# A change to a kernel

A Trainium2 kernel in raw Bass. Each change is traced through the code before it is run; then its result is given, and at the end why.

## The inputs

From the reference program:

~~~python
kernel_name = 'mk_flamingo_gated_d4_seqx_r8_8bc4fb'
~~~

The reference program's inputs, by name, type and shape:

~~~text
x: float32 [16, 128, 256]
ctx_2048: float32 [16, 128, 256]
g_xattn: float32 [4]
g_ffn: float32 [4]
L0_xattn_ssm_kernel: float32 [16, 256]
L0_xattn_D: float32 [16]
L0_ffn_router_w: float32 [64, 256]
L0_ffn_gate_up_proj: float32 [64, 128, 256]
L0_ffn_down_proj: float32 [64, 256, 64]
L0_ffn_shared_gate_w: float32 [64, 256]
L0_ffn_shared_up_w: float32 [64, 256]
L0_ffn_shared_down_w: float32 [256, 64]
L0_ffn_shared_expert_gate_w: float32 [1, 256]
L1_xattn_Wq: float32 [256, 256]
L1_xattn_Wk: float32 [256, 256]
L1_xattn_Wv: float32 [256, 256]
L1_ffn_router_w: float32 [256, 8]
L1_ffn_w1: float32 [8, 256, 1024]
L1_ffn_w2: float32 [8, 512, 256]
L1_ffn_w_gate: float32 [256, 1024]
L1_ffn_w_up: float32 [256, 1024]
L1_ffn_w_down: float32 [1024, 256]
L2_xattn_Wq: float32 [256, 256]
L2_xattn_bq: float32 [256]
L2_xattn_Wkv: float32 [256, 512]
L2_xattn_bkv: float32 [512]
L2_xattn_Wp: float32 [256, 256]
L2_xattn_bp: float32 [256]
L2_ffn_W1: float32 [1024, 256]
L2_ffn_b1: float32 [1024]
L2_ffn_W2: float32 [256, 1024]
L2_ffn_b2: float32 [256]
L2_ffn_s_act1: float32 [1]
L2_ffn_s_act2: float32 [1]
L3_ffn_w1: float32 [1024, 256]
L3_ffn_w2: float32 [256, 1024]
~~~

## The kernel

This version passes the check below. Parts that the changes do not touch are left out, as marked.

~~~python
from contextlib import ExitStack, contextmanager
import numpy as np
import concourse.bass as bass
from concourse import mybir
F32 = mybir.dt.float32
F16 = mybir.dt.float16
BF16 = mybir.dt.bfloat16
ALU = mybir.AluOpType
ACT = mybir.ActivationFunctionType
AXX = mybir.AxisListType.X
P = 128
NB = 16
D = 256
KT = D // P
T = NB * P
# ... lines 16 to 19 left out
    sh = Shared()
    def sb(n, shape, dt=F32):
        return ctx.enter_context(nc.sbuf_tensor(n, shape, dt))
    sh.X = sb("X", [P, NB, D])
    sh.H = sb("H", [P, NB, D])
    sh.gates = sb("gates", [P, 8])
    graw = sb("graw", [P, 8])
    sh.eps = sb("eps", [P, 1])
    sh.ident = sb("ident", [P, P])
    sh.ident16 = sb("ident16", [P, P], BF16)
    sh.identh = sb("identh", [P, P], F16)
# ... lines 31 to 35 left out
        def _(sp):
            sp.dma_start(graw[:, 0:4], g_xattn.partition_broadcast(P)).then_inc(s_load, 16)
            sp.dma_start(graw[:, 4:8], g_ffn.partition_broadcast(P)).then_inc(s_load, 16)
        @block.gpsimd
        def _(pool):
            nc.gpsimd.memset(sh.eps[:, :], EPS).then_inc(s_set, 1)
            nc.gpsimd.memset(sh.ident[:, :], 0.0).then_inc(s_set, 1)
            pool.wait_ge(s_set, 2)
            nc.gpsimd.affine_select(out=sh.ident[:, :], in_=sh.ident[:, :], compare_op=ALU.not_equal, fill=1.0,
                                    base=0, pattern=[[-1, P]], channel_multiplier=1).then_inc(s_ident, 1)
        @block.vector
        def _(dve):
            dve.wait_ge(s_ident, 1)
            nc.vector.tensor_copy(sh.ident16[:, :], sh.ident[:, :])
            nc.vector.tensor_copy(sh.identh[:, :], sh.ident[:, :])
    sh.graw = graw
# ... lines 52 to 58 left out
        self.nc, self.sh = nc, sh
# ... lines 60 to 92 left out
    def whole(self, eng):
        eng.wait_ge(self.s_norm, NB)
def long_convolution(nc, sh, x, ctx_flip, ctxT_flip, ssm_pad, ssm_D):
    NH, HD = 16, 8
# ... lines 97 to 102 left out
    Q = 4
# ... lines 104 to 109 left out
        def sb(n, shape, dt=F32):
            return ctx.enter_context(nc.sbuf_tensor("conv_" + n, shape, dt))
        def sem(n):
            return nc.alloc_semaphore(name="conv_" + n)
# ... lines 114 to 130 left out
        gate = sh.gates[:, 0:1]
        S = ctx.enter_context(nc.psum_tensor("conv_S", [P, NS, HG, 512], F32))
        Y = ctx.enter_context(nc.psum_tensor("conv_Y", [P, 2, 512], F32))
# ... lines 134 to 141 left out
        def scaled(k):
            g = k % NG
            h = g % 2 * CG + g // 2
            return toep[:, h:h + NP * 2 + 1:NP * 2, :]
# ... lines 146 to 237 left out
                def low(c):
                    pool.wait_ge(s_khi, c + 1)
                    nc.gpsimd.tensor_tensor(parts[:, 3, quarter(c), :], kf[:, quarter(c), :], parts[:, 2, quarter(c), :],
                                            ALU.subtract).then_inc(s_klo, 1)
# ... lines 242 to 268 left out
                def low(c):
                    dve.wait_ge(s_qhi, c + 1)
                    nc.vector.tensor_tensor(parts[:, 1, quarter(c), :], sh.H[:, quarter(c), :], parts[:, 0, quarter(c), :],
                                            ALU.subtract).then_inc(s_qlo, 1)
# ... lines 273 to 277 left out
                def output(b):
                    dve.wait_ge(s_Y, (b + 1) * NP)
                    nc.vector.scalar_tensor_tensor(out=sh.X[:, b, :], in0=Y[:, b % 2, 0:D], scalar=gate,
                                                   in1=sh.X[:, b, :], op0=ALU.mult, op1=ALU.add).then_inc(s_res, 1)
# ... lines 282 to 350 left out
    PAIRS = NB // 2
    def __init__(self, nc, ctx, sh, name, norm=None):
        self.nc, self.sh, self.norm = nc, sh, norm
        self.s_hi, self.s_lo, self.s_T, self.s_even, self.s_odd = (
            nc.alloc_semaphore(name=f"{name}_{n}") for n in ("hi", "lo", "T", "even", "odd"))
        self.parts = ctx.enter_context(nc.sbuf_tensor(name + "_parts", [P, 2, 2, 2, D], F16))
        self.TP = ctx.enter_context(nc.psum_tensor(name + "_TP", [P, 2, 2, 8 * P], F16))
# ... lines 358 to 366 left out
    def target(self, p, par):
        return self.sh.hT[:, :, :, bass.ds((p * 2 + par) * P, P)]
    def transposes(self, slot, par):
        return self.TP[:, slot, par, 0:2 * KT * P].rearrange("p (a k c) -> p a k c", a=2, k=KT)
    def vector(self, dve):
        nc, sh = self.nc, self.sh
# ... lines 373 to 388 left out
        nc, sh = self.nc, self.sh
# ... lines 390 to 420 left out
    def whole(self, eng):
        eng.wait_ge(self.s_even, self.PAIRS + 2)
        eng.wait_ge(self.s_odd, self.PAIRS + 2)
class NormTransposed:
    Q = 4
    QUARTERS = NB // Q
    PAIRS = NB // 2
    BANKS = 4
    def __init__(self, nc, ctx, sh, name):
        self.nc, self.sh = nc, sh
        self.s_stats, self.s_mv, self.s_std, self.s_rstd, self.s_shift, self.s_norm, self.s_T, self.s_hi, self.s_lo = (
            nc.alloc_semaphore(name=f"{name}_{x}") for x in ("stats", "mv", "std", "rstd", "shift", "norm", "T", "hi", "lo"))
# ... lines 433 to 435 left out
        self.TP = ctx.enter_context(nc.psum_tensor(name + "_TP", [P, self.BANKS, 2, KT, P], F32))
    def quarter(self, c):
        return slice(c * self.Q, (c + 1) * self.Q)
    def target(self, part, p):
        return self.sh.hT[:, part, :, p * 2 * P:(p + 1) * 2 * P].rearrange("p k (t c) -> p k t c", t=2)
    def turned(self, p):
        return self.TP[:, p % self.BANKS, :, :, :].rearrange("p t k c -> p k t c")
    def vector(self, dve):
        nc, sh = self.nc, self.sh
# ... lines 445 to 457 left out
        def low(p):
            dve.wait_ge(self.s_hi, p + 1)
            nc.vector.tensor_tensor(self.target(1, p), self.turned(p), self.target(0, p), ALU.subtract).then_inc(self.s_lo, 1)
# ... lines 461 to 471 left out
        nc, sh = self.nc, self.sh
# ... lines 473 to 510 left out
    def whole(self, eng):
        eng.wait_ge(self.s_lo, self.PAIRS)
# ... lines 513 to 515 left out
        def _(sp):
            for step in steps:
                step.sync(sp)
        @block.scalar
        def _(act):
            for step in steps:
                step.scalar(act)
        @block.vector
        def _(dve):
            for step in steps:
                step.vector(dve)
        @block.tensor
        def _(pe):
            for step in steps:
                step.tensor(pe)
PRODUCTS = ((0, 0), (0, 1), (1, 0))
# ... lines 532 to 540 left out
        self.nc, self.sh, self.m, self.w = nc, sh, m, w
        self.n = m.tiles // m.chunk
        self.s_load = [nc.alloc_semaphore(name=f"{name}_load{i}") for i in range(self.n)]
        self.s_hi, self.s_lo = (nc.alloc_semaphore(name=f"{name}_{x}") for x in ("hi", "lo"))
        sh.W = ctx.enter_context(nc.sbuf_tensor(name, [P, m.tiles + 2 * m.chunk, 2, TW], F16))
# ... lines 546 to 572 left out
TAKEN = -3.0e38
# ... lines 574 to 578 left out
        def sb(n, shape, dt=F32):
            return ctx.enter_context(nc.sbuf_tensor(f"{name}_{n}", shape, dt))
        def sem(n):
            return nc.alloc_semaphore(name=f"{name}_{n}")
# ... lines 583 to 592 left out
        inv = sb("inv", [P, NB])
# ... lines 594 to 599 left out
        s_load, s_hi, s_lo, s_L, s_d, s_e, s_comb, s_CT, s_ct, s_out, s_Lc = map(sem, (
            "load", "hi", "lo", "L", "chain", "exp", "comb", "CT", "ct", "out", "Lc"))
        with nc.Block() as block:
            @block.sync
            def _(sp):
                sp.dma_start(rw[:, :, :], router).then_inc(s_load, 16)
                load.sync(sp)
                load.landed(sp)
                sp.wait_ge(s_ct, 1)
                sp.dma_start(weights_T, combT[:, :]).then_inc(s_out, 16)
                sp.wait_ge(s_out, 16)
# ... lines 611 to 681 left out
def experts(nc, sh, m, load, weights_T, gate, name):
# ... lines 683 to 686 left out
    with ExitStack() as ctx:
        def sb(n, shape, dt=F32):
            return ctx.enter_context(nc.sbuf_tensor(f"{name}_{n}", shape, dt))
# ... lines 690 to 698 left out
        U = ctx.enter_context(nc.psum_tensor(name + "_U", [P, 2, CT], F32))
        O = ctx.enter_context(nc.psum_tensor(name + "_O", [P, CT // P, D], F32))
        s_wb, s_G, s_U, s_sg, s_t1, s_a, s_hi, s_lo, s_O = map(sems2, ("wb", "G", "U", "sg", "t1", "a", "hi", "lo", "O"))
        s_res = nc.alloc_semaphore(name=name + "_res")
        s_zero = nc.alloc_semaphore(name=name + "_zero")
# ... lines 704 to 723 left out
            def _(sp):
                def step(c, f, u, n):
                    sp.wait_ge(s_t1[u], n + 1)
                    for half in range(2):
                        src = weights_T[bass.ds(f * 2 + half, 1), bass.ds(c * CT, CT)].to_broadcast([P // 2, CT])
                        sp.dma_start(wb[half * 64:half * 64 + 64, u, :], src).then_inc(s_wb[u], 16)
                with sp.Fori(0, NC) as c:
                    steps(sp, c, lambda f, u, n: step(c, f, u, n))
# ... lines 732 to 771 left out
                def output(c):
                    u = (NF - 1) % 2
                    dve.wait_ge(s_O[u], (c + 1) * uses[u] + 1)
                    xs = sh.X[:, bass.ds(c * (CT // P), CT // P), :]
                    nc.vector.scalar_tensor_tensor(out=xs, in0=O[:, :, :], scalar=gate, in1=xs, op0=ALU.mult,
                                                   op1=ALU.add).then_inc(s_res, 1)
# ... lines 778 to 828 left out
class LoadSplit:
    def __init__(self, nc, ctx, items, name):
        self.nc, self.items = nc, items
        self.s_load = [nc.alloc_semaphore(name=f"{name}_load{i}") for i in range(len(items))]
        self.s_hi = nc.alloc_semaphore(name=name + "_hi")
        self.stages = [ctx.enter_context(nc.sbuf_tensor(f"{name}_stage{i}", [P, src.shape[1]], F32)) for i, (_, src) in enumerate(items)]
    def sync(self, sp):
        for s_load, stage, (_, src) in zip(self.s_load, self.stages, self.items):
            sp.dma_start(stage[:, :], src).then_inc(s_load, 16)
    def scalar(self, act):
        for s_load, stage, (dst, _) in zip(self.s_load, self.stages, self.items):
# ... lines 840 to 842 left out
        for i, (stage, (dst, _)) in enumerate(zip(self.stages, self.items)):
# ... lines 844 to 847 left out
def rms_attention(nc, sh, ctxT, weights, gate, clear):
    NH, HD = 32, 8
# ... lines 850 to 852 left out
    HALF = NG // 2
    NR = 4
# ... lines 855 to 857 left out
    RING = 3
    with ExitStack() as ctx:
        def sb(n, shape, dt=F32, where=ctx):
            return where.enter_context(nc.sbuf_tensor("rms_" + n, shape, dt))
        def sem(n):
            return nc.alloc_semaphore(name="rms_" + n)
# ... lines 864 to 869 left out
        s_n, s_hi, s_lo, s_vx, s_zero = map(sem, ("n", "hi", "lo", "vx", "zero"))
# ... lines 871 to 900 left out
                    def _(sp):
                        sp.dma_start(fq[:, :, :].rearrange("p k n -> p (k n)"), weights["q"]).then_inc(s_fq, 16)
                        sp.dma_start(fkv[:, :, :].rearrange("p k n -> p (k n)"), weights["kv"]).then_inc(s_fkv, 16)
                        src = ctxT.rearrange("p (k n) -> p k n", k=KT)
                        for c in range(QUARTERS):
                            sp.dma_start(fc[:, :, c * CQ:(c + 1) * CQ], src[:, :, c * CQ:(c + 1) * CQ]).then_inc(s_fc[c], 16)
# ... lines 907 to 916 left out
                    def _(act):
                        turned.scalar(act)
                    @block.vector
                    def _(dve):
                        turned.vector(dve)
                    @block.tensor
                    def _(pe):
                        turned.tensor(pe)
# ... lines 925 to 930 left out
                def _(sp):
                    n = clear.shape[0] // P
                    sp.wait_ge(s_zero, 1)
                    for i in range(n):
                        sp.dma_start(clear[i * P:(i + 1) * P, :], nothing[:, :]).then_inc(s_clear, 16)
                    sp.wait_ge(s_clear, 16 * n)
# ... lines 937 to 1016 left out
        E = sb("E", [P, NR, 2, HALF, P])
        oT = sb("oT", [P, 2, HALF, P])
        inv = sb("inv", [P, 2, NH // 2])
        on = sb("on", [P, 2, NH // 2, HD])
        TT = ctx.enter_context(nc.psum_tensor("rms_TT", [P, NG, P], F16))
        S = ctx.enter_context(nc.psum_tensor("rms_S", [P, 2, 2, HALF, P], F32))
        O = ctx.enter_context(nc.psum_tensor("rms_O", [P, 2, HALF, P], F32))
        B = ctx.enter_context(nc.psum_tensor("rms_B", [P, HALF, GH, SLOT], F32))
        s_TQ, s_TK, s_qT, s_kT, s_S, s_E, s_O, s_oT, s_B, s_inv, s_on, s_res = map(sem, (
            "TQ", "TK", "qT", "kT", "S", "E", "O", "oT", "B", "inv", "on", "res"))
# ... lines 1027 to 1029 left out
            def _(pool):
                for t in range(2, NB):
                    pool.wait_ge(s_TK, t - 1)
                    stacks(pool, t)
                    pool.wait_ge(s_O, 2 * (t - 1))
                    values_staged(t)
# ... lines 1036 to 1161 left out
SLOT_TILE = 256
SLOT_TILES = 2 * T // SLOT_TILE + 7
def sparse_mixture(nc, sh, w, router, xs_rows, ys_rows, gate, name):
    NE, NT, NS = 8, 40, 8
    CT = 512
# ... lines 1167 to 1170 left out
    with ExitStack() as ctx:
        def sb(n, shape, dt=F32):
            return ctx.enter_context(nc.sbuf_tensor(f"{name}_{n}", shape, dt))
        def sem(n):
            return nc.alloc_semaphore(name=f"{name}_{n}")
# ... lines 1176 to 1190 left out
        taken = sb("taken", [P, NB, NE])
        taken16 = sb("taken16", [P, NB, NE], F16)
        place = sb("place", [P, NB, NE])
        sums = sb("sums", [P, 8, NB])
# ... lines 1195 to 1198 left out
        before = sb("before", [P, NE, NE])
# ... lines 1200 to 1209 left out
        xs = sb("xs", [P, 3, 4, SLOT_TILE], F16)
        ys = sb("ys", [P, 2, 2, D])
        GU = ctx.enter_context(nc.psum_tensor(name + "_GU", [P, 4, 1024], F16))
        O = ctx.enter_context(nc.psum_tensor(name + "_O", [P, 4, D], F32))
# ... lines 1214 to 1223 left out
        s_G, s_U, s_sg, s_a, s_phi, s_plo, s_D, s_y, s_res, s_comb = map(sem, (
            "G", "U", "sg", "a", "phi", "plo", "D", "y", "res", "comb"))
# ... lines 1226 to 1240 left out
        with nc.Block() as block:
# ... lines 1242 to 1411 left out
                def output(c):
                    x = sh.X[:, 4 * c:4 * c + 4, :]
                    nc.vector.scalar_tensor_tensor(out=x, in0=O[:, :, :], scalar=gate, in1=x, op0=ALU.mult, op1=ALU.add).then_inc(s_res, 1)
                    dve.wait_ge(s_res, c + 1)
# ... lines 1416 to 1454 left out
            def _(pe):
# ... lines 1456 to 1472 left out
                def positions():
                    pe.wait_ge(s_M, 1)
                    pe.wait_ge(s_const, 3)
                    nc.tensor.matmul(CP[:, 0:NB * NE], tri[:, :], taken16[:, :, :].rearrange("p t e -> p (t e)"), start=True, stop=False,
                                     skip_group_check=True)
                    for t in range(NB):
                        n = NB - t
                        last = nc.tensor.matmul(CP[:, (t + 1) * NE:(NB + 1) * NE].rearrange("p (n e) -> p n e", e=NE), ones[:, :],
                                                taken16[:, t:t + 1, :].to_broadcast([P, n, NE]), start=False, stop=t == NB - 1,
                                                skip_group_check=True)
# ... lines 1483 to 1524 left out
                def down_dense(i):
# ... lines 1526 to 1530 left out
                    for sub in range(4):
                        for n, (xp, wp) in enumerate(PRODUCTS):
                            last = nc.tensor.matmul(O[:, sub, :], ap[:, i % 2, xp, sub * P:(sub + 1) * P], W[:, f, wp, 4 * P:TW],
                                                    start=f == 0 and n == 0 and sub % 2 == 0, stop=f == NS - 1 and n == 2,
                                                    skip_group_check=True)
                    return last
                def down_slots(i):
# ... lines 1538 to 1543 left out
                    for half in range(2):
                        f = owner_of[s] + (NS + 2 * pair + half)
                        for sub in range(2):
                            lo = half * SLOT_TILE + sub * P
                            for n, (xp, wp) in enumerate(PRODUCTS):
                                last = nc.tensor.matmul(O[:, s % 2 * 2 + sub, :], ap[:, i % 2, xp, lo:lo + P], W[:, bass.ds(f, 1), wp, 4 * P:TW],
                                                        start=pair == half == sub == n == 0, stop=pair == 1 and half == 1 and n == 2,
                                                        skip_group_check=True)
# ... lines 1552 to 1569 left out
class TokensTransposed:
    def __init__(self, nc, ctx, sh, name, ints, ready):
        self.nc, self.sh, self.ints, self.ready = nc, sh, ints, ready
        self.s_T, self.s_read = (nc.alloc_semaphore(name=f"{name}_{n}") for n in ("T", "read"))
        self.TP = ctx.enter_context(nc.psum_tensor(name + "_TP", [P, 2, 4, P], F32))
# ... lines 1575 to 1591 left out
class QuantisedWeights:
    F, NF = 1024, 8
    def __init__(self, nc, ctx, a):
        self.nc, self.a = nc, a
        def sb(n, shape, dt=F32):
            return ctx.enter_context(nc.sbuf_tensor("qf_" + n, shape, dt))
# ... lines 1598 to 1604 left out
    def prepare(self, ctx):
        nc = self.nc
        def sb(n, shape, dt=F32):
            return ctx.enter_context(nc.sbuf_tensor("qf_" + n, shape, dt))
# ... lines 1609 to 1611 left out
        self.s_load, self.s_am, self.s_amx, self.s_c, self.s_w = (
            nc.alloc_semaphore(name="qf_" + n) for n in ("load", "am", "amx", "wchain", "weights"))
# ... lines 1614 to 1661 left out
def quantised_attention(nc, sh, a, gate, next_weights, next_gate):
    NH, HD = 16, 16
# ... lines 1664 to 1667 left out
    with ExitStack() as ctx:
        def sb(n, shape, dt=F32, where=ctx):
            return where.enter_context(nc.sbuf_tensor("qa_" + n, shape, dt))
        def sem(n):
            return nc.alloc_semaphore(name="qa_" + n)
        qT = sb("qT", [P, NG, T], F16)
        kT = sb("kT", [P, NG, T], F16)
        V = sb("V", [P, NB, D], BF16)
        sq = sb("sq", [P, NB, NH])
        wp = sb("wp", [P, 2, KT * D], F16)
        Q, PAIRS = 4, NB // 2
        with ExitStack() as inner:
# ... lines 1680 to 1714 left out
            def target(part, p):
                return sh.hT[:, part, :, 2 * p * P:(2 * p + 2) * P]
            def turned(p):
                return HT[:, p % 2, :, :, :].rearrange("p k i q -> p k (i q)")
# ... lines 1719 to 1727 left out
            with nc.Block() as block:
# ... lines 1729 to 1778 left out
                def _(pe):
                    def project(p, which, parts, w, done):
# ... lines 1781 to 1802 left out
                    def values(n):
# ... lines 1804 to 1868 left out
                def _(act):
# ... lines 1870 to 1922 left out
                    nc.scalar.activation(wp[:, 0, :], wpf[:, :], ACT.Copy).then_inc(s_wphi, 1)
# ... lines 1924 to 1926 left out
                def _(dve):
                    chained = chain_on(dve, s_chain)
                    def statistics(c):
                        for t in range(c * Q, (c + 1) * Q):
                            nc.vector.bn_stats(stats[:, t, :], sh.X[:, t, :]).then_inc(s_stats, 1)
# ... lines 1932 to 1934 left out
                    def scales(c):
                        dve.wait_ge(s_std, c + 1)
                        nc.vector.reciprocal(rstd[:, quarter(c)], std[:, quarter(c)]).then_inc(s_rstd, 1)
# ... lines 1938 to 1940 left out
                    def low(p):
                        dve.wait_ge(s_hi, p + 1)
                        nc.vector.tensor_tensor(target(1, p), turned(p), target(0, p), ALU.subtract).then_inc(s_lo, 1)
                    def divided(p, scales_, inverse, floor, freed):
                        psum = by_head(QP[:, p % 2, :, :].rearrange("p i d -> p (i d)"))
                        flat, inv = of_pair(scales_, p), of_pair(inverse, p)
# ... lines 1947 to 1949 left out
                        nc.vector.tensor_tensor(by_head(Z[:, p % 3, :]), psum, inv.unsqueeze(2).to_broadcast(wide), ALU.mult).then_inc(freed, 1)
                        dve.wait_ge(freed, p + 1)
                    def keys(p):
# ... lines 1953 to 1959 left out
                        nc.vector.tensor_tensor(by_head(z), by_head(z), of_pair(sk, p).unsqueeze(2).to_broadcast(wide), ALU.mult).then_inc(s_kz, 1)
                    def queries(p):
# ... lines 1962 to 1966 left out
                        chained(nc.vector.tensor_scalar(z, z, MAGIC, MAGIC, ALU.add, ALU.subtract))
                        dve.wait_ge(s_Tk, p + 1)
                        nc.vector.tensor_scalar(slots(p, 0), by_head(z), 127.0, -127.0, ALU.min, ALU.max).then_inc(s_qi, 1)
                    def value_integers():
# ... lines 1971 to 1974 left out
                        chained(nc.vector.reciprocal(rsv[:, :], sv[:, :]))
                        for m in range(KT):
                            last = nc.vector.tensor_scalar(vT[:, m, :], vT[:, m, :], rsv[:, m:m + 1], MAGIC, ALU.mult, ALU.add)
# ... lines 1978 to 1988 left out
                    low(0)
                    next_weights.magnitudes(dve, 0)
                    low(1)
                    next_weights.magnitudes(dve, 1)
                    low(2)
                    dve.wait_ge(s_wp, 32)
                    nc.vector.tensor_scalar(bp[:, :], bp[:, :], gate, None, ALU.mult).then_inc(s_bp, 1)
                    low(3)
                    next_weights.scales(dve, next_gate)
                    low(4)
                    next_weights.divided(dve, 0)
                    next_weights.rounded(dve, 0)
                    low(5)
                    next_weights.integers(dve, 0)
                    next_weights.hidden_bias(dve)
                    low(6)
                    next_weights.output_bias(dve)
                    low(7)
                    value_integers()
                    for m in range(KT):
                        nc.vector.tensor_scalar(wpf[:, m * D:(m + 1) * D], wpf[:, m * D:(m + 1) * D], sv[:, m:m + 1], None, ALU.mult).then_inc(s_wps, 1)
                    for p in range(PAIRS):
                        queries(p)
                        if p == 3:
                            next_weights.divided(dve, 1)
                        if p == 4:
                            next_weights.rounded(dve, 1)
                        if p == 5:
                            next_weights.integers(dve, 1)
                    dve.wait_ge(s_wphi, 1)
                    nc.vector.tensor_tensor(wp[:, 1, :], wpf[:, :], wp[:, 0, :], ALU.subtract)
                    scales_ = sq[:, :, :].rearrange("p t h -> p (t h)")
                    nc.vector.tensor_scalar(scales_, scales_, float(HD) ** -0.5, None, ALU.mult)
        units = NB * NH
        pairs_of_units = units // 2
        RING = 4
        LAG = 8
        QW, BANKS = 512, 7
        mx = sb("mx", [P, RING])
# ... lines 2028 to 2039 stand in the diff
        def whole(k):
            return 2 * k, (0, 1, 2, 3), ((1, 2, 3, 4), (2, 3, 4, 5))[k % 2]
        def second_half(k):
# ... lines 2043 to 2049 stand in the diff
                    for u in range(units):
                        sp.wait_ge(s_E, u + 1)
                        if u >= RING:
                            sp.wait_ge(s_cast, u - RING + 1)
# ... lines 2054 to 2065 stand in the diff
                        u, parts, banks = a_pass
                        t, h = divmod(u, NH)
                        g, j = divmod(h, GH)
                        rows = slice(j * SLOT, (j + 1) * SLOT)
                        for i in chosen:
                            last = nc.tensor.matmul(S[:, banks[i], :], qT[rows, g, t * P:(t + 1) * P], kT[rows, g, parts[i] * QW:(parts[i] + 1) * QW],
                                                    start=True, stop=True)
                        return last
# ... lines 2074 to 2081 stand in the diff
                        last.then_inc(s_V, 1)
                    def passed(k, step):
                        if k >= 0:
                            pe.wait_ge(s_mx, 3 * k + step + 1)
                    def start_whole(k):
# ... lines 2087 to 2116 stand in the diff
                        for i in range(2):
                            u = 2 * p + i
                            if u >= RING:
# ... lines 2120 to 2126 stand in the diff
                        u, parts, banks = a_pass
                        t, h = divmod(u, NH)
                        dve.wait_ge(s_S, n + 1)
# ... lines 2130 to 2215 stand in the diff
        done[0] += 1
        ins.then_inc(s, 1)
        eng.wait_ge(s, done[0])
    return chained
def quantised_ffn(nc, sh, weights):
    NF = weights.NF
    Q = 4
    NQ = NB // Q
    CT = Q * P
    RING = 3
    w1, w2, b1, b2, c = weights.w1, weights.w2, weights.b1, weights.b2, weights.c
    with ExitStack() as ctx:
        def sb(n, shape, dt=F32):
            return ctx.enter_context(nc.sbuf_tensor("qf_" + n, shape, dt))
        def sem(n):
            return nc.alloc_semaphore(name="qf_" + n)
        stats = sb("stats", [P, NB, 6])
        mv = sb("mv", [P, NB, 2])
        std, rstd, scale, shift = (sb(x, [P, NB]) for x in ("std", "rstd", "scale", "shift"))
# ... lines 2235 to 2240 left out
        Hp = ctx.enter_context(nc.psum_tensor("qf_H", [P, RING, CT], F32))
        TI = ctx.enter_context(nc.psum_tensor("qf_TI", [P, KT, Q, P], F16))
        O = ctx.enter_context(nc.psum_tensor("qf_O", [P, 2, Q, D], F32))
        (s_ones, s_stats, s_mv, s_std, s_rstd, s_scale, s_shift, s_norm, s_Z, s_ints, s_TI, s_hT, s_H, s_r, s_z, s_hq, s_D, s_O, s_res) = map(sem, (
            "ones", "stats", "mv", "std", "rstd", "scale", "shift", "norm", "Z", "ints", "TI", "hT", "H", "r", "z", "hq", "D", "O", "res"))
        def quarter(q):
            return slice(q * Q, (q + 1) * Q)
        with nc.Block() as block:
            @block.gpsimd
            def _(pool):
                nc.gpsimd.memset(ones[:, :], 1.0).then_inc(s_ones, 1)
            @block.tensor
            def _(pe):
# ... lines 2254 to 2261 left out
                def hidden(n):
                    q, f = divmod(n, NF)
# ... lines 2264 to 2266 left out
                    for k in range(KT):
                        last = nc.tensor.matmul(Hp[:, n % RING, :], w1[:, k * weights.F + f * P:k * weights.F + (f + 1) * P],
                                                sh.hT[:, 0, k, q * CT:(q + 1) * CT], start=k == 0, stop=k == KT - 1)
                    last.then_inc(s_H, 1)
                def biases(q):
                    if q >= 2:
                        pe.wait_ge(s_res, 2 * (q - 1))
                    for i in range(Q):
                        nc.tensor.matmul(O[:, q % 2, i, :], ones[0:1, :], b2[0:1, :], start=i % 2 == 0, stop=False, skip_group_check=True)
# ... lines 2276 to 2300 left out
            def _(act):
# ... lines 2302 to 2304 left out
                def normalise(t):
                    act.wait_ge(s_shift, t // Q + 1)
                    nc.scalar.activation(sh.H[:, t, :], sh.X[:, t, :], ACT.Identity, bias=shift[:, t:t + 1], scale=scale[:, t:t + 1]).then_inc(s_norm, 1)
# ... lines 2308 to 2311 left out
                def relu(n):
# ... lines 2313 to 2316 left out
                    nc.scalar.activation(r[:, n % RING, :], Hp[:, n % RING, :], ACT.Relu, bias=b1[:, f:f + 1], scale=c[:, 4:5]).then_inc(s_r, 1)
# ... lines 2318 to 2331 left out
            def _(dve):
                def statistics(q):
                    for t in range(q * Q, (q + 1) * Q):
                        nc.vector.bn_stats(stats[:, t, :], sh.X[:, t, :]).then_inc(s_stats, 1)
# ... lines 2336 to 2338 left out
                def scales(q):
                    dve.wait_ge(s_std, q + 1)
                    nc.vector.reciprocal(rstd[:, quarter(q)], std[:, quarter(q)]).then_inc(s_rstd, 1)
                    dve.wait_ge(s_rstd, q + 1)
                    nc.vector.tensor_scalar(scale[:, quarter(q)], rstd[:, quarter(q)], weights.rsa[:, 0:1], None, ALU.mult).then_inc(s_scale, 1)
# ... lines 2344 to 2346 left out
                def integers(q):
                    dve.wait_ge(s_norm, (q + 1) * Q)
                    nc.vector.tensor_scalar(Z[:, q % 2, :, :], sh.H[:, quarter(q), :], MAGIC, MAGIC, ALU.add, ALU.subtract).then_inc(s_Z, 1)
                    dve.wait_ge(s_Z, q + 1)
                    nc.vector.tensor_scalar(ints[:, quarter(q), :], Z[:, q % 2, :, :], 7.0, -8.0, ALU.min, ALU.max).then_inc(s_ints, 1)
                def rounded(n):
                    dve.wait_ge(s_r, n + 1)
                    nc.vector.tensor_scalar(z[:, n % 2, :], r[:, n % RING, :], 15.0, MAGIC, ALU.min, ALU.add).then_inc(s_z, 1)
# ... lines 2355 to 2358 left out
                def output(q):
                    dve.wait_ge(s_O, q + 1)
                    for pair in range(2):
                        xs = sh.X[:, q * Q + 2 * pair:q * Q + 2 * pair + 2, :]
                        nc.vector.scalar_tensor_tensor(out=xs, in0=O[:, q % 2, 2 * pair:2 * pair + 2, :], scalar=c[:, 5:6], in1=xs, op0=ALU.mult,
                                                       op1=ALU.add).then_inc(s_res, 1)
# ... lines 2365 to 2381 left out
class TernaryWeights:
    F, NF = 1024, 8
# ... lines 2384 to 2388 left out
    def prepare(self, ctx):
        nc, F, NF = self.nc, self.F, self.NF
        def sb(n, shape, dt=F32):
            return ctx.enter_context(nc.sbuf_tensor("tf_" + n, shape, dt))
        def sem(n):
            return nc.alloc_semaphore(name="tf_" + n)
# ... lines 2395 to 2402 left out
        self.s_f1, self.s_f2, self.s_c, self.s_n1, self.s_s2, self.s_n2, self.s_w, self.s_out, self.s_in = map(sem, (
            "f1", "f2", "wchain", "n1", "s2", "n2", "turned", "scales_out", "scales_in"))
# ... lines 2405 to 2461 left out
def causal_attention(nc, sh, a, gate, next_weights):
    NH, HD = 16, 16
# ... lines 2464 to 2466 left out
    HALF = NG // 2
    CW = 32
    CG = P // CW
    SCALE = float(HD) ** -0.5
    AHEAD, SHIFTED = 3, 2
    Q = 4
    with ExitStack() as ctx:
        def sb(n, shape, dt=F32):
            return ctx.enter_context(nc.sbuf_tensor("ca_" + n, shape, dt))
        def sem(n):
            return nc.alloc_semaphore(name="ca_" + n)
# ... lines 2478 to 2492 left out
        E = sb("E", [P, 2, 2, HALF, P])
        oT = sb("oT", [P, CG, P])
        inv = sb("inv", [P, NH])
# ... lines 2496 to 2500 left out
        O = ctx.enter_context(nc.psum_tensor("ca_O", [P, CG, P], F32))
        B = ctx.enter_context(nc.psum_tensor("ca_B", [P, CG, CG, CW], F32))
# ... lines 2503 to 2510 left out
        with nc.Block() as block:
            @block.sync
            def _(sp):
                for c in range(NB // Q):
                    sp.dma_start(cx[:, quarter(c), :], a["ctx"][quarter(c)].rearrange("b p d -> p b d")).then_inc(s_cx[c], 16)
                next_weights.load(sp)
                next_weights.turn(sp)
# ... lines 2518 to 2597 left out
            def _(dve):
# ... lines 2599 to 2627 left out
                def output(t):
                    heads = B[:, :, :, :].rearrange("p b c s -> p (b c) s")
# ... lines 2630 to 2679 left out
            def _(pe):
# ... lines 2681 to 2720 left out
                def values(t, r):
# ... lines 2722 to 2768 left out
def ternary_ffn(nc, sh, weights, gate, out):
    F, NF = weights.F, weights.NF
    Q = 4
# ... lines 2772 to 2774 left out
        def sb(n, shape, dt=F32):
            return ctx.enter_context(nc.sbuf_tensor("tf_" + n, shape, dt))
        def sem(n):
            return nc.alloc_semaphore(name="tf_" + n)
# ... lines 2779 to 2791 left out
        TP = ctx.enter_context(nc.psum_tensor("tf_TP", [P, 2, NF, P], F16))
        TI = ctx.enter_context(nc.psum_tensor("tf_TI", [P, KT, Q, P], F16))
        O = ctx.enter_context(nc.psum_tensor("tf_O", [P, 2, D], F32))
# ... lines 2795 to 2802 left out
            def _(sp):
                for c in range(NQ):
                    sp.wait_ge(s_res, (c + 1) * Q)
                    sp.dma_start(out[quarter(c)].rearrange("b p d -> p b d"), sh.X[:, quarter(c), :]).then_inc(s_out, 16)
                sp.wait_ge(s_out, 16 * NQ)
            @block.gpsimd
            def _(pool):
                nc.gpsimd.memset(magic[:, :], -MAGIC).then_inc(s_magic, 1)
                for t in range(NB):
                    pool.wait_ge(s_tmp, t + 1)
                    nc.gpsimd.tensor_tensor(sh.X[:, t, :], sh.X[:, t, :], tmp[:, t % 2, :], ALU.add).then_inc(s_res, 1)
# ... lines 2814 to 2834 left out
                def turned(t):
                    pe.wait_ge(s_gi, t + 1)
                    if t >= 2:
                        pe.wait_ge(s_gT, t - 1)
                    for f in range(NF):
                        last = nc.tensor.transpose(TP[:, t % 2, f, :], gi[:, t % 2, f * P:(f + 1) * P], sh.identh[:, :])
                    last.then_inc(s_T, 1)
# ... lines 2842 to 2882 left out
                def turned(t):
                    act.wait_ge(s_T, t + 1)
                    if t >= 2:
                        act.wait_ge(s_O, t - 1)
                    nc.scalar.activation(gT[:, t % 2, :, :], TP[:, t % 2, :, :], ACT.Copy).then_inc(s_gT, 1)
# ... lines 2888 to 2977 left out
    before = nc.snapshot_sems()
# ... lines 2979 to 2983 left out
        sh = make_shared(nc, ctx, a["g_xattn"], a["g_ffn"])
        with own_semaphores(nc):
            long_convolution(nc, sh, a["x"], a["ctx_flip"], a["ctxT_flip"], a["ssm_pad"], a["ssm_D"])
        sh.hT = ctx.enter_context(nc.sbuf_tensor("hT", [P, 2, KT, T], F16))
# ... lines 2988 to 3074 left out
~~~

## The check

Each version is built for the chip and then run in the instruction-level simulator with its race detector on. The run must end, and the outputs must be finite and agree with the reference within bounds. A version can fail by a data race, a semaphore race, a deadlock, NaN or inf, wrong values, a read of memory that it has not written, or a refusal by the build. The simulator fills memory that was never written with NaN and refuses most reads of bytes that still belong to an earlier tile. The race detector takes semaphore waits and drains, with what follows from them, as order. Queue order serves between TensorE's matmuls and transposes, except in the row-tile case below; on another engine it does not order a compute instruction's write after an earlier compute instruction's read, whatever the distance. It also counts as data races, when nothing orders them, two engines on one PSUM bank and 32-partition quadrant, reads included; two matmuls from different row tiles of one tiling mode into one bank and quadrant; and two Pool instructions in which different Q7 cores both read or both write the same 16 partitions, the cores being counted from each operand's start partition. A wait on an engine's compute instruction covers its earlier compute instructions. Most reads of SBUF or PSUM bytes last written under another tensor's name are refused, padding included.

## Change 1, to the kernel above

~~~diff
--- before.py
+++ after.py
@@ -2028,12 +2028,17 @@
         first_mx = sb("first_mx", [P, 2])
         nb = sb("nb", [P, 2, 2])
         sums = sb("sums", [P, NB * NH])
+        inv = sb("inv", [P, 2, NH])
+        oT = sb("oT", [P, KT, P])
+        o16 = sb("o16", [P, 2, KT, P], F16)
+        y = sb("y", [P, D])
         scores = sb("scores", [P, RING, T])
         U8, U16 = mybir.dt.uint8, mybir.dt.uint16
         e8 = sb("e8", [P, RING, T], U8)
         eT = sb("eT", [P, RING, NB // 2, P], U16)
         pT = sb("pT", [P, RING, NB, P], BF16)
-        s_S, s_mx, s_nb, s_E, s_cast, s_V, s_o = map(sem, ("S", "mx", "nb", "E", "cast", "V", "o"))
+        s_S, s_mx, s_nb, s_E, s_cast, s_V, s_o, s_inv, s_scaled, s_turned, s_oT, s_ohi, s_olo, s_Y, s_y, s_out = map(sem, (
+            "S", "mx", "nb", "E", "cast", "V", "o", "inv", "scaled", "turned", "oT", "ohi", "olo", "Y", "y", "out"))
         s_X = [sem(f"X{i}") for i in range(RING)]
         def first_half(k):
             return 2 * k + 1, (0, 1), ((5, 6), (0, 1))[k % 2]
@@ -2043,7 +2048,13 @@
             return 2 * k + 1, (2, 3), ((5, 6), (0, 1))[k % 2]
         with ExitStack() as pctx:
             S = pctx.enter_context(nc.psum_tensor("qa_S", [P, BANKS, QW], F32))
-            O = pctx.enter_context(nc.psum_tensor("qa_O", [P, NH * HD], F32))
+            OY = pctx.enter_context(nc.psum_tensor("qa_OY", [P, 2, NH * HD], F32))
+            O, Y = OY[:, 0, :], OY[:, 1, :]
+            PER_TILE = NH // 2
+            EVACUATED, TURNED, TAKEN, PRODUCT, ADDED = 11, 13, 13, 15, 16
+            def tile_at(k, offset):
+                t, late = divmod(k - offset, PER_TILE)
+                return t if late == 0 and 0 <= t < NB else None
             with nc.Block() as block:
                 @block.sync
                 def _(sp):
@@ -2054,12 +2065,34 @@
                         sp.dma_start_transpose(eT[:, u % RING, :, :], e8[:, u % RING, :].bitcast(U16)).then_inc(s_X[u % RING], 16)
                 @block.gpsimd
                 def _(pool):
-                    for u in range(units):
+                    def scaled(t):
+                        pool.wait_ge(s_inv, t + 1)
+                        pool.wait_ge(s_o, t + 1)
+                        o = sh.H[:, t, :].rearrange("p (h d) -> p h d", h=NH)
+                        nc.gpsimd.tensor_tensor(o, o, inv[:, t % 2, :].unsqueeze(2).to_broadcast([P, NH, HD]), ALU.mult).then_inc(s_scaled, 1)
+                    def halves(t):
+                        pool.wait_ge(s_oT, t + 1)
+                        if t:
+                            pool.wait_ge(s_Y, t)
+                        nc.gpsimd.tensor_copy(o16[:, 0, :, :], oT[:, :, :]).then_inc(s_ohi, 1)
+                        pool.wait_ge(s_ohi, t + 1)
+                        nc.gpsimd.tensor_tensor(o16[:, 1, :, :], oT[:, :, :], o16[:, 0, :, :], ALU.subtract).then_inc(s_olo, 1)
+                    def residual(t):
+                        pool.wait_ge(s_y, t + 1)
+                        nc.gpsimd.tensor_tensor(sh.X[:, t, :], sh.X[:, t, :], y[:, :], ALU.add).then_inc(s_out, 1)
+                    def cast(u):
                         pool.wait_ge(s_X[u % RING], 16 * (u // RING + 1))
                         if u >= RING:
                             pool.wait_ge(s_V, u - RING + 1)
                         pairs = eT[:, u % RING, :, :].rearrange("p b q -> p (b q)").bitcast(U8).rearrange("p (b q r) -> p b r q", q=P, r=2)
                         nc.gpsimd.tensor_copy(pT[:, u % RING, :, :].rearrange("p (b r) q -> p b r q", r=2), pairs).then_inc(s_cast, 1)
+                    for k in range(RING // 2, pairs_of_units + ADDED):
+                        for step, offset in ((scaled, EVACUATED + 1), (halves, TAKEN + 1), (residual, ADDED + 1)):
+                            if tile_at(k, offset) is not None:
+                                step(tile_at(k, offset))
+                        for u in (2 * k - RING, 2 * k - RING + 1):
+                            if u < units:
+                                cast(u)
                 @block.tensor
                 def _(pe):
                     def quarters(a_pass, chosen):
@@ -2074,8 +2107,6 @@
                     def values(u):
                         t, h = divmod(u, NH)
                         pe.wait_ge(s_cast, u + 1)
-                        if h == 0 and t >= 1:
-                            pe.wait_ge(s_o, t)
                         for b in range(NB):
                             last = nc.tensor.matmul(O[:, h * HD:(h + 1) * HD], pT[:, u % RING, b, :],
                                                     V[:, b, h * HD:(h + 1) * HD], start=b == 0, stop=b == NB - 1)
@@ -2087,30 +2118,66 @@
                         quarters(whole(k), (1, 2, 3) if k % 2 == 0 else (0, 1, 2))
                     quarters(first_half(0), (0, 1)).then_inc(s_S, 1)
                     start_whole(0)
-                    for k in range(pairs_of_units):
-                        passed(k - 1, 2)
-                        quarters(whole(k), (0,) if k % 2 == 0 else (3,)).then_inc(s_S, 1)
-                        if k + 1 < pairs_of_units:
-                            quarters(first_half(k + 1), (1,) if k % 2 else (0,))
-                        passed(k, 0)
-                        quarters(second_half(k), (0, 1)).then_inc(s_S, 1)
-                        if 2 * k >= LAG:
+                    def bank_left(k):
+                        for left, offset in ((s_o, EVACUATED + 1), (s_oT, TAKEN + 1), (s_y, ADDED + 1)):
+                            if tile_at(k, offset) is not None:
+                                pe.wait_ge(left, tile_at(k, offset) + 1)
+                    def turned(t):
+                        pe.wait_ge(s_scaled, t + 1)
+                        for m in range(KT):
+                            last = nc.tensor.transpose(Y[:, m * P:(m + 1) * P], sh.H[:, t, m * P:(m + 1) * P], sh.ident[:, :])
+                        last.then_inc(s_turned, 1)
+                    def projected(t, part):
+                        if part == 0:
+                            pe.wait_ge(s_olo, t + 1)
+                        for n in range(3 * KT):
+                            (x, w), m = PRODUCTS[n // KT], n % KT
+                            last = nc.tensor.matmul(Y[:, part * P:(part + 1) * P], o16[:, x, m, :], wp[:, w, m * D + part * P:m * D + (part + 1) * P],
+                                                    start=n == 0, stop=n == 3 * KT - 1)
+                        if part:
+                            last.then_inc(s_Y, 1)
+                    for k in range(pairs_of_units + ADDED):
+                        if k < pairs_of_units:
+                            passed(k - 1, 2)
+                            quarters(whole(k), (0,) if k % 2 == 0 else (3,)).then_inc(s_S, 1)
+                            if k + 1 < pairs_of_units:
+                                quarters(first_half(k + 1), (1,) if k % 2 else (0,))
+                            passed(k, 0)
+                            quarters(second_half(k), (0, 1)).then_inc(s_S, 1)
+                        bank_left(k)
+                        if 0 <= 2 * k - LAG < units:
                             values(2 * k - LAG)
                             values(2 * k + 1 - LAG)
+                        if tile_at(k, TURNED) is not None:
+                            turned(tile_at(k, TURNED))
+                        for part in range(2):
+                            if tile_at(k, PRODUCT + part) is not None:
+                                projected(tile_at(k, PRODUCT + part), part)
                         if k + 1 < pairs_of_units:
                             passed(k, 1)
                             quarters(first_half(k + 1), (0,) if k % 2 else (1,)).then_inc(s_S, 1)
                             start_whole(k + 1)
-                    for u in range(units - LAG, units):
-                        values(u)
                 @block.scalar
                 def _(act):
-                    def output(t):
+                    def evacuated(t):
                         act.wait_ge(s_V, t * NH + NH)
-                        nc.scalar.activation(sh.H[:, t, :], O[:, :], ACT.Copy).then_inc(s_o, 1)
-                    for p in range(units // 2):
-                        if 2 * p % NH == LAG - 2 and 2 * p >= NH:
-                            output(2 * p // NH - 1)
+                        nc.scalar.activation(sh.H[:, t, :], O, ACT.Copy).then_inc(s_o, 1)
+                    def taken(t):
+                        act.wait_ge(s_turned, t + 1)
+                        if t:
+                            act.wait_ge(s_olo, t)
+                        nc.scalar.activation(oT[:, :, :].rearrange("p m q -> p (m q)"), Y, ACT.Copy).then_inc(s_oT, 1)
+                    def gated(t):
+                        act.wait_ge(s_Y, t + 1)
+                        if t:
+                            act.wait_ge(s_out, t)
+                        nc.scalar.activation(y[:, :], Y, ACT.Copy, scale=gate).then_inc(s_y, 1)
+                    for p in range(pairs_of_units + ADDED):
+                        for step, offset in ((evacuated, EVACUATED), (taken, TAKEN), (gated, ADDED)):
+                            if tile_at(p, offset) is not None:
+                                step(tile_at(p, offset))
+                        if p >= pairs_of_units:
+                            continue
                         act.wait_ge(s_mx, 3 * p + 3)
                         nc.scalar.activation(nb[:, p % 2, :], mx[:, 2 * p % RING:2 * p % RING + 2], ACT.Copy, bias=LN255, scale=-1.0).then_inc(s_nb, 1)
                         act.wait_ge(s_nb, p + 1)
@@ -2120,7 +2187,6 @@
                                 act.wait_ge(s_X[u % RING], 16 * (u // RING))
                             nc.scalar.activation(e8[:, u % RING, :], scores[:, u % RING, :], ACT.Exp, bias=nb[:, p % 2, i:i + 1],
                                                  accum_out=sums[:, u:u + 1]).then_inc(s_E, 1)
-                    output(NB - 1)
                 @block.vector
                 def _(dve):
                     def maximum(a_pass, n, so_far, greatest):
@@ -2130,86 +2196,22 @@
                         target = scores[:, u % RING, parts[0] * QW:(parts[-1] + 1) * QW].rearrange("p (b c) -> p b c", c=QW)
                         nc.vector.tensor_scalar(target, S[:, banks[0]:banks[-1] + 1, :], sq[:, t, h:h + 1], so_far,
                                                 ALU.mult, ALU.max, accum_out=greatest).then_inc(s_mx, 1)
+                    def inverses(t):
+                        dve.wait_ge(s_E, t * NH + NH)
+                        if t >= 2:
+                            dve.wait_ge(s_scaled, t - 1)
+                        nc.vector.reciprocal(inv[:, t % 2, :], sums[:, t * NH:(t + 1) * NH]).then_inc(s_inv, 1)
                     for k in range(pairs_of_units):
                         first, a, b = first_mx[:, k % 2:k % 2 + 1], 2 * k % RING, (2 * k + 1) % RING
                         if 2 * k >= RING:
                             dve.wait_ge(s_E, 2 * k + 2 - RING)
+                        if k > PER_TILE and k % PER_TILE == 1:
+                            inverses(k // PER_TILE - 1)
                         maximum(first_half(k), 3 * k, None, first)
                         maximum(whole(k), 3 * k + 1, None, mx[:, a:a + 1])
                         dve.wait_ge(s_mx, 3 * k + 1)
                         maximum(second_half(k), 3 * k + 2, first, mx[:, b:b + 1])
-        scaled_projection(nc, sh, sums, wp, gate, NH)
-def scaled_projection(nc, sh, sums, wp, gate, heads):
-    PAIRS = NB // 2
-    with ExitStack() as ctx:
-        def sb(n, shape, dt=F32):
-            return ctx.enter_context(nc.sbuf_tensor("qa_" + n, shape, dt))
-        def sem(n):
-            return nc.alloc_semaphore(name="qa_out_" + n)
-        inv = sb("inv", [P, NB, heads])
-        TP = ctx.enter_context(nc.psum_tensor("qa_oT_TP", [P, 3, KT, 2, P], F32))
-        Q = ctx.enter_context(nc.psum_tensor("qa_out", [P, 3, 2, D], F32))
-        s_inv, s_scaled, s_T, s_hi, s_lo, s_mm, s_res = map(sem, ("inv", "scaled", "T", "hi", "lo", "mm", "res"))
-        def target(part, p):
-            return sh.hT[:, part, :, 2 * p * P:(2 * p + 2) * P]
-        def turned(p):
-            return TP[:, p % 3, :, :, :].rearrange("p k i q -> p k (i q)")
-        with nc.Block() as block:
-            @block.gpsimd
-            def _(pool):
-                pool.wait_ge(s_inv, 1)
-                for t in range(NB):
-                    h = sh.H[:, t, :].rearrange("p (h d) -> p h d", h=heads)
-                    nc.gpsimd.tensor_tensor(h, h, inv[:, t, :].unsqueeze(2).to_broadcast([P, heads, D // heads]), ALU.mult).then_inc(s_scaled, 1)
-            @block.scalar
-            def _(act):
-                for p in range(PAIRS):
-                    act.wait_ge(s_T, p + 1)
-                    nc.scalar.activation(target(0, p), turned(p), ACT.Copy).then_inc(s_hi, 1)
-            @block.vector
-            def _(dve):
-                def low(p):
-                    dve.wait_ge(s_hi, p + 1)
-                    nc.vector.tensor_tensor(target(1, p), turned(p), target(0, p), ALU.subtract).then_inc(s_lo, 1)
-                def residual(p):
-                    dve.wait_ge(s_mm, p + 1)
-                    xs = sh.X[:, 2 * p:2 * p + 2, :]
-                    nc.vector.scalar_tensor_tensor(out=xs, in0=Q[:, p % 3, :, :], scalar=gate, in1=xs, op0=ALU.mult, op1=ALU.add).then_inc(s_res, 1)
-                nc.vector.reciprocal(inv[:, :, :].rearrange("p t h -> p (t h)"), sums[:, :]).then_inc(s_inv, 1)
-                low(0)
-                low(1)
-                for p in range(PAIRS):
-                    if p + 2 < PAIRS:
-                        low(p + 2)
-                    residual(p)
-            @block.tensor
-            def _(pe):
-                def transposes(p):
-                    pe.wait_ge(s_scaled, 2 * p + 2)
-                    if p >= 3:
-                        pe.wait_ge(s_lo, p - 2)
-                    for i in range(2):
-                        for k in range(KT):
-                            last = nc.tensor.transpose(TP[:, p % 3, k, i, :], sh.H[:, 2 * p + i, k * P:(k + 1) * P], sh.ident[:, :])
-                    last.then_inc(s_T, 1)
-                def project(p):
-                    pe.wait_ge(s_lo, p + 1)
-                    if p >= 3:
-                        pe.wait_ge(s_res, p - 2)
-                    for i in range(2):
-                        n = 0
-                        for x, w in PRODUCTS:
-                            for k in range(KT):
-                                last = nc.tensor.matmul(Q[:, p % 3, i, :], sh.hT[:, x, k, (2 * p + i) * P:(2 * p + i + 1) * P],
-                                                        wp[:, w, k * D:(k + 1) * D], start=n == 0, stop=n == 5, skip_group_check=True)
-                                n += 1
-                    last.then_inc(s_mm, 1)
-                transposes(0)
-                transposes(1)
-                for p in range(PAIRS):
-                    if p + 2 < PAIRS:
-                        transposes(p + 2)
-                    project(p)
+                    inverses(NB - 1)
 def chain_on(eng, s, start=0):
     done = [start]
     def chained(ins):
~~~

### Trace

1. Hunks in order.
   - Allocations: `inv [P,2,NH]`, `oT`, `o16`, `y`, plus nine semaphores.
   - PSUM: `O` becomes half of `OY [P,2,256]` F32. `Y` is the other half. Step constants and `tile_at` are added.
   - Pool: `scaled`, `halves` and `residual` run between the casts.
   - TensorE: the `s_o` wait leaves `values`. `bank_left`, `turned` and `projected` join, and the loop runs 144 trips.
   - ScalarE: `evacuated`, `taken`, `gated`.
   - VectorE: `inverses`. `scaled_projection` goes away.

2. Space. `S` is 7 × 2 KiB and `OY` is 2 × 256 × 4 = 2 KiB, so 8 banks, with `OY` in the last one. Any other PSUM tensors live in `ctx` would stand in left-out lines; the removed projection needed 6 + 6 KiB in that same outer scope. SBUF gains 128 + 1024 + 1024 + 1024 bytes and loses the old 1 KiB `inv`, so growth is small.

3. The hazard this layout makes: `O` and `Y` share one bank and quadrants, so TensorE writes to either half may not meet a ScalarE read of either half. With units = 256 and PER_TILE = 8, the trips for tile t are:
   - last values: 2k+1-8 = 16t+15, k = 8t+11
   - `evacuated`: p = 8t+11
   - `turned` and `taken`: 8t+13
   - products: 8t+15 and 8t+16
   - `gated`: 8t+16
   - `bank_left` waits: k = 8t+12 (`s_o`), 8t+14 (`s_oT`), 8t+17 (`s_y`)

4. Can a matmul enter the bank during `evacuated(t)`? It waits for `s_V` = 16t+16, reached at the end of trip 8t+11. That trip is 3 modulo 8, so neither `turned` (5) nor `projected` (7, 0) follows in it. The next bank write is in trip 8t+12, after `pe.wait_ge(left, ...)` on `s_o` ≥ t+1. The removed `h == 0` wait is thereby replaced: unit 16t+16 is issued at k = 8t+12.

5. Same question for `taken(t)`. `turned` comes after the values of trip 8t+13 and increments `s_turned` on its last transpose. The rest of that trip writes `S` only, and trip 8t+14 begins bank work after `s_oT` ≥ t+1. For `gated(t)`, part 1 of trip 8t+16 increments `s_Y` after that trip's values, and trip 8t+17 waits `s_y`. All three reads are fenced on both sides.

6. Accumulation bits. Do the start flags of one half spoil the other? The Trainium skill's PSUM page says a first matmul clears bits over the whole bank but leaves data. Every group here (16 matmuls of a head, 6 of a product part) is issued without another group inside it, and transposes do not accumulate. Part 0 is complete before later starts clear its bits, and its data stay until `gated`.

7. Deadlock, middle trip. Pool trip kp casts units 2kp-4 and 2kp-3. The latter needs `s_V` ≥ 2kp-6, i.e. TensorE values of trip kp. TensorE trip k needs `s_cast` for unit 2k-7, from Pool trip k-2. No cycle there.
   - Pool `scaled(t)` at 8t+12 needs ScalarE's p = 8t+11, whose evacuation precedes that trip's exp. It needs TensorE trip 8t+11, hence VectorE's first maximum of k = 8t+11, hence exps through p = 8t+9. Those need older casts only.
   - TensorE `turned` at 8t+13 needs that `scaled`, which follows Pool trip 8t+11.
   - `halves` at Pool 8t+14 needs `taken` at p = 8t+13. TensorE asks for `s_olo` at 8t+15, when Pool trip 8t+13 needs only TensorE's 8t+13 values.
   - `residual` at 8t+17 needs `gated` at 8t+16; TensorE trip 8t+16 needs nothing later.

8. VectorE. `inverses(t)` runs at k = 8t+9: k = 9 gives t = 0, k = 121 gives 14, and 15 follows the loop. `s_E` ≥ 16t+16 is met by exps through p = 8t+7. `s_scaled` ≥ t-1 frees the slot of tile t-2, scaled at Pool trip 8t-4. No circle, and `inverses` leaves the `s_mx` counts alone.

9. First and last trips. Pool starts at k = 2 with units 0 and 1; `2*k - RING` is never negative. TensorE values begin at k = 4 and end at k = 131 with unit 255. Tile 15: evacuated 131, `turned` 133, products 135 and 136, `gated` 136, `residual` 137, all below 144. ScalarE skips exps from p = 128 through `continue`, after its steps. `tile_at` rejects negative and over-large tiles.

10. Buffer reuse.
    - `oT`: ScalarE rewrites it after `s_olo` ≥ t, and both Pool reads precede that increment.
    - `o16`: Pool rewrites after `s_Y` ≥ t, past both product parts. Pool's own earlier read of `o16[:, 0]` is ordered too, since TensorE waited on `s_olo` before `s_Y`. The subtract waits `s_ohi`.
    - `y`: rewritten after `s_out` ≥ t, read after `s_y`.
    - `sh.H[:, t]`: written, scaled in place after `s_o`, transposed after `s_scaled`.
    - `sh.X[:, t]` is touched only by Pool among the new code. All Pool operands start at partition 0, so each core keeps its own partitions.

11. Does the older `nb[:, p % 2]` rewrite still have order against exps of p-2? `s_mx` ≥ 3p+3 comes from VectorE trip p, which waited `s_E` ≥ 2p-2, covering them.

12. Values. `Y[:, m*P:...]` holds features by tokens; `oT` copies it with the same (m q) order. `o16[:, x, m, :]` as stationary gives tokens on output partitions. `wp[:, w, m*D + part*P:...]` picks 128 columns. Six matmuls cover three products by two k-tiles, with start at 0 and stop at 5. The gate moves to ScalarE's scale, and the add to Pool: the same formula as before.

13. Operand legality. Pool touches no PSUM: `sh.H`, `inv`, `oT`, `o16`, `y` and `sh.X` are all SBUF. The skill's ScalarE page allows a per-partition scale; `gate` already serves as a VectorE per-partition scalar. fp32 transposes with `sh.ident` write fp32 `Y`. Names reused in the left-out inner scope cannot be checked; `qa_inv` existed before and its old owner is removed.

14. Weighing: no step ended in a fault. The riskiest access is ScalarE's read of `Y` or `O` in the bank where values keep landing; `bank_left(k)` before the values, together with the step order modulo 8, closes it. What remains open is space and naming in unseen lines. The forecast is a pass.

Verdict before the run: it passes the check (chance of passing: 88 in 100).

### Result

The version passed the check. It also gave the right result on a Trainium2 chip.

## Why change 1 passed

A near version deadlocked:

~~~text
DeadlockException: Deadlock detected!
simulate(): machine quiescent with 47 timeline(s) still parked — deadlock:
  core 0 I-19106: parked on SemWait { wait: SyncWait { sync_type: semaphore, id: 166, ant_name: Some("qa_cast"), wait_mode: sem_ge_imm, wait_value: Some(1), wait_reg: None }, receive_overhead_ns: 0 }
  core 0 I-19863: parked on SemWait { wait: SyncWait { sync_type: semaphore, id: 178, ant_name: Some("qa_X0"), wait_mode: sem_ge_imm, wait_value: Some(32), wait_reg: None }, receive_overhead_ns: 8 }
[cut]
~~~

From that version to this one:

~~~diff
--- before.py
+++ after.py
@@ -2087,5 +2087,5 @@
                         pairs = eT[:, u % RING, :, :].rearrange("p b q -> p (b q)").bitcast(U8).rearrange("p (b q r) -> p b r q", q=P, r=2)
                         nc.gpsimd.tensor_copy(pT[:, u % RING, :, :].rearrange("p (b r) q -> p b r q", r=2), pairs).then_inc(s_cast, 1)
-                    for k in range(LAG // 2, pairs_of_units + ADDED):
+                    for k in range(RING // 2, pairs_of_units + ADDED):
                         for step, offset in ((scaled, EVACUATED + 1), (halves, TAKEN + 1), (residual, ADDED + 1)):
                             if tile_at(k, offset) is not None:
@@ -2131,7 +2131,8 @@
                         if part == 0:
                             pe.wait_ge(s_olo, t + 1)
-                        for n in range(3 * part, 3 * part + 3):
+                        for n in range(3 * KT):
                             (x, w), m = PRODUCTS[n // KT], n % KT
-                            last = nc.tensor.matmul(Y[:, :], o16[:, x, m, :], wp[:, w, m * D:(m + 1) * D], start=n == 0, stop=n == 5, skip_group_check=True)
+                            last = nc.tensor.matmul(Y[:, part * P:(part + 1) * P], o16[:, x, m, :], wp[:, w, m * D + part * P:m * D + (part + 1) * P],
+                                                    start=n == 0, stop=n == 3 * KT - 1)
                         if part:
                             last.then_inc(s_Y, 1)
~~~

The easiest break was the Pool loop bound. A Pool trip casts units `2*k - RING` and `2*k - RING + 1`. With RING = 4, `range(RING // 2, ...)` starts at k = 2 and gives units 0 and 1. By trip counts taken from the code, trip 129 casts 254 and 255, and from trip 130 on the units are 256 or more and are skipped by `if u < units`, so every unit is cast once.

The near version started at `LAG // 2` = 4, so its first cast was unit 4 and units 0 to 3 were never cast. That cast waits `s_X[0]` ≥ 16 * (4 // 4 + 1) = 32, which fits the printed `qa_X0` wait; ScalarE's exp of unit 8 waits `s_X[0]` for the same 32, and the message does not say which of the two it is. The second increment comes from the transpose of unit 4, which first waits `s_cast` ≥ 4 - 4 + 1 = 1. TensorE's `values(0)` waits `s_cast` ≥ 1 too. The printed `qa_cast` wait of 1 fits either; which instruction it is, the message does not say. Nothing can raise `s_cast` before the cast of unit 4, so the circle is closed. The rule comes from the code's own waits, confirmed by the message.

The shared bank of `O` and `Y` was the other risk: `bank_left(k)` precedes each trip's bank writes, and each accumulation group is issued whole.

The trace in hindsight. Steps 7 and 9 decided it: step 9 has Pool start at k = 2 with units 0 and 1, and step 7 pairs a TensorE trip k with the cast of unit 2k-7 in Pool trip k-2. Recounted, both hold, as do the bank trips 8t+12, 8t+14 and 8t+17 of step 3.

Step 6 rested on a guess: "transposes do not accumulate" is stated by the Trainium skill for 1- and 2-byte elements, while these are fp32. The correct values settle this kernel's case. Steps 2 and 13 left space and names in left-out lines open; the build and the chip run settle them.

To carry over. When a loop's start and its index offset are both built from constants such as RING and LAG, compute the first trip's index and confirm that unit 0 is handled, then check which wait depends on it.
